# A change to a kernel

A Trainium2 kernel in raw Bass. Each change is traced through the code before it is run; then its result is given, and at the end why.

## The inputs

From the reference program:

~~~python
kernel_name = 'mk_gnn_resnorm_d1_gnn_r8_658456'
_drawn_inputs = setup_inputs
def setup_inputs(seed: int=0):
    np.random.seed(seed)
    _w = jnp.asarray
    def _rec_inputs():
        import jax
        import jax.numpy as jnp
        _gk = jax.random.key(seed)
        x = -0.0005121 + 1.001 * jax.random.normal(jax.random.fold_in(_gk, 1), (12500, 64), jnp.float32)
        src = jax.random.randint(jax.random.fold_in(_gk, 2), (400000,), 0, 12500, jnp.int32)
        dst = jnp.minimum((12500 * jax.random.uniform(jax.random.fold_in(_gk, 3), (400000,)) ** 2.0).astype(jnp.int32), 99999)
        _o = jnp.argsort(dst, stable=True)
        src = src[_o]
        dst = dst[_o]
        edge_attr_64 = -9.77346e-05 + 0.999888 * jax.random.normal(jax.random.fold_in(_gk, 12), (400000, 64), jnp.float32)
        return (x, src, dst, edge_attr_64)
    x, src, dst, edge_attr_64 = _rec_inputs()
    def _L0_gnn_setup():
        import jax, jax.numpy as jnp
        import numpy as np
        N_NODES = 6250
        N_EDGES = 100000
        NDIM_IN = 64
        EDIM = 64
        NDIM_OUT = 64
        key = jax.random.key(seed)
        ks = jax.random.split(key, 8)
        def xav(k, shape):
            fan_in, fan_out = (shape[0], shape[-1])
            std = np.sqrt(2.0) * np.sqrt(2.0 / (fan_in + fan_out))
            return jax.random.normal(k, shape, dtype=jnp.float32) * std
        return {'nfeats': jax.random.normal(ks[0], (N_NODES, NDIM_IN), dtype=jnp.float32), 'efeats': jax.random.normal(ks[1], (N_EDGES, EDIM), dtype=jnp.float32), 'W_ne': xav(ks[2], (NDIM_IN + EDIM, NDIM_OUT)), 'W_attn': xav(ks[3], (2 * NDIM_IN + EDIM, 1)), 'b_attn': jnp.zeros((1,), dtype=jnp.float32), 'W_out': xav(ks[4], (NDIM_IN + NDIM_OUT, NDIM_OUT)), 'src': jax.random.randint(ks[5], (N_EDGES,), 0, N_NODES, dtype=jnp.int64 if jax.config.jax_enable_x64 else jnp.int32), 'dst': jax.random.randint(ks[6], (N_EDGES,), 0, N_NODES, dtype=jnp.int64 if jax.config.jax_enable_x64 else jnp.int32)}
    _L0_gnn_all = _L0_gnn_setup()
    _L0_gnn_in = {k: v for k, v in _L0_gnn_all.items() if k in ('W_ne', 'W_attn', 'b_attn', 'W_out')}
    del _L0_gnn_all
    return {'x': x, 'src': src, 'dst': dst, 'edge_attr_64': edge_attr_64, 'L0_gnn_W_ne': _L0_gnn_in['W_ne'], 'L0_gnn_W_attn': _L0_gnn_in['W_attn'], 'L0_gnn_b_attn': _L0_gnn_in['b_attn'], 'L0_gnn_W_out': _L0_gnn_in['W_out']}
def setup_inputs(seed=0):
    import zlib
    import numpy as np
    out = dict(_drawn_inputs(seed))
    spreads = {}
    factors = {}
    for name, (base, spread) in spreads.items():
        noise = np.random.default_rng([zlib.crc32(name.encode()), seed]).standard_normal(out[name].shape)
        drawn = base * np.exp(spread * noise) if base else spread * noise
        out[name] = jnp.asarray(drawn.astype(out[name].dtype))
    for name, factor in factors.items():
        out[name] = (out[name] * factor).astype(out[name].dtype)
    return out
~~~

## The kernel

This version passes the check below.

~~~python
from contextlib import ExitStack
import concourse.bass as bass
from concourse import mybir
F32 = mybir.dt.float32
I32 = mybir.dt.int32
U32 = mybir.dt.uint32
ALU = mybir.AluOpType
ACT = mybir.ActivationFunctionType
AX = mybir.AxisListType.X
AXY = mybir.AxisListType.XY
P = 128
J = 8
ST = P * J
RING = 10
LAG = 2
LEAD = 3
AHEAD = 3
F = 64
XW = F + 1
LEADIN = 15
EF_AT = 529
ONE_PAST = EF_AT + 8 * F
SLOT = 1056
AW = 2 * XW
SLOPE = 0.01
EPS = 1e-5
FAR = 2.0 ** 48
UNSEEN = 1e24
KEEP = 1e30
TINY = 1e-30
CB = 14
def graph_attention(nc, x, src, dst, ef, w_ne, w_att, b_att, w_out, out):
    N, E = x.shape[0], src.shape[0]
    NB = -(-N // P)
    NL = N - (NB - 1) * P
    NT = -(-E // ST)
    JL = (E - (NT - 1) * ST) // P
    TURNS = (NT - 1) // RING
    PAIRS = NB // 2
    YT = YS = 7
    TC = -(-NT // P)
    OCT = NB // 8
    NR = NB - 8 * OCT
    assert TURNS * RING == NT - 1 and JL * P + (NT - 1) * ST == E and 4 < JL < J
    assert 0 < NR <= 4 and OCT >= 4 and OCT % 2 == 0 and E >= ST
    assert YT * YS == PAIRS and 2 * PAIRS == NB and YS <= RING and YT < TURNS - 1
    chunks = [(b, min(CB, NB - b)) for b in range(0, NB, CB)]
    ctx = ExitStack()
    with ctx:
        def sb(name, shape, dt=F32):
            return ctx.enter_context(nc.sbuf_tensor(name, shape, dt))
        def ps(name, shape, dt=F32):
            return ctx.enter_context(nc.psum_tensor(name, shape, dt))
        def sem(name):
            return ctx.enter_context(nc.semaphore(name))
        bounds_i = nc.dram_tensor("bounds_i", (TC * P, 2), I32, kind="Internal").ap()
        bounds_f = nc.dram_tensor("bounds_f", (TC * P, 2), F32, kind="Internal").ap()
        scores = nc.dram_tensor("scores", (2, ST), F32, kind="Internal").ap()
        ident = sb("ident", [P, P])
        pcol_i = sb("pcol_i", [P, 1], I32)
        pcol = sb("pcol", [P, 1])
        wcol_i = sb("wcol_i", [P, NB + 1], I32)
        wshift = sb("wshift", [P, NB + 1])
        wa = sb("wa", [P, 3 * F])
        ba = sb("ba", [P, 1])
        wne = sb("wne", [P, F])
        wneT = sb("wneT", [F, P])
        wo_xx = sb("wo_xx", [P, 2 * F])
        xs = sb("xs", [P, 2 * F])
        xsT = sb("xsT", [P, P])
        wo_z = sb("wo_z", [F, F])
        wz = sb("wz", [P, F])
        xt = sb("xt", [P, NB, F])
        y1 = sb("y1", [P, NB + 2, F])
        y0 = y1[:, 2:NB + 2, :]
        acc = sb("acc", [P, (NB + 1) * AW])
        accv = acc[:, :].rearrange("p (b f) -> p b f", f=AW)
        node = sb("node", [P, NB + 1, 3])
        V = sb("V", [P, LEADIN + RING * SLOT + (J - 1) * XW + 2 * (EF_AT - J + 1) - SLOT])
        Vs = V[:, LEADIN:LEADIN + RING * SLOT].rearrange("p (s w) -> p s w", w=SLOT)
        Vx = Vs[:, :, 0:J * XW].rearrange("p s (j w) -> p s j w", w=XW)
        Ve = Vs[:, :, EF_AT:EF_AT + J * F].rearrange("p s (j f) -> p s j f", f=F)
        srcs = sb("srcs", [P, RING, J], U32)
        dbc = sb("dbc", [P, 2, ST], I32)
        ubc = sb("ubc", [P, 2, ST])
        dnone = sb("dnone", [P, ST - JL * P], I32)
        trip = sb("trip", [1, TC * P * 2], I32)
        lowf = sb("lowf", [P, NT, 2])
        nidbias = sb("nidbias", [P, NT])
        half = sb("half", [P, NT, 2])
        keep = sb("keep", [P, NT, 2])
        low = sb("low", [P, TC, 2])
        low_i = sb("low_i", [P, TC, 4], I32)
        bi = sb("bi", [P, TC, 2], I32)
        bf = sb("bf", [P, TC, 2])
        prod = sb("prod", [P, J * 2 * F])
        u = sb("u", [P, 2, J])
        um = sb("um", [P, ST])
        e1 = sb("e1", [P, ST])
        zb = sb("zb", [P, ST])
        zT = dbc[:, :, :].bitcast(F32)
        pT = sb("pT", [P, 2, 512])
        nbias = sb("nbias", [P, 1])
        wnode = sb("wnode", [P, 3])
        slopes = sb("slopes", [P, 3])
        bounds = sb("bounds", [P, 3])
        cmax = sb("cmax", [P, 1])
        nn = sb("nn", [P, 1])
        ebias = sb("ebias", [P, 3])
        alpha = sb("alpha", [P, 2])
        picked = sb("picked", [P, 2, 3])
        rl = sb("rl", [P, NB])
        mean = sb("mean", [P, 8])
        var = sb("var", [P, NB])
        rstd = sb("rstd", [P, NB])
        raw = acc[:, :].bitcast(I32)
        dst_t = raw[:, 0:TC * ST].rearrange("p (c e) -> p c e", c=TC)
        psE = ps("psE", [P, ST])
        psS = ps("psS", [P, ST])
        psT = ps("psT", [P, 2, 512])
        psG = ps("psG", [P, 512])
        psM = ps("psM", [P, 512])
        wa_v = psM[:, 0:2 * F].rearrange("p (k f) -> p k f", f=F)
        xT_y = psM[:, P:2 * P]
        y_out = psM[:, 2 * P:3 * P]
        w_in = sem("w_in")
        x_in = [sem(f"x_in{c}") for c in range(len(chunks))]
        xr_in = sem("xr_in")
        dt_in = sem("dt_in")
        d_in = [sem(f"d_in{r}") for r in range(2)]
        u_in = [sem(f"u_in{r}") for r in range(2)]
        u_out = sem("u_out")
        idx_in = [sem(f"idx_in{s}") for s in range(RING)]
        ef_in = [sem(f"ef_in{s}") for s in range(RING)]
        h_in = [sem(f"h_in{s}") for s in range(RING)]
        bounds_out = sem("bounds_out")
        trip_in = sem("trip_in")
        lowf_in = sem("lowf_in")
        out_done = sem("out_done")
        pool_step = sem("pool_step")
        consts = sem("consts")
        dve_step = sem("dve_step")
        xpad = sem("xpad")
        dnone_set = sem("dnone_set")
        wo_cleared = sem("wo_cleared")
        wa_copied = sem("wa_copied")
        acc_cleared = sem("acc_cleared")
        bounds_ready = sem("bounds_ready")
        wt_ready = sem("wt_ready")
        wt_copied = sem("wt_copied")
        wz_ready = sem("wz_ready")
        wz_copied = sem("wz_copied")
        xs_ready = sem("xs_ready")
        y_ready = sem("y_ready")
        y_copied = sem("y_copied")
        v_free = [sem(f"v_free{s}") for s in range(RING)]
        sq_done = sem("sq_done")
        e_done = sem("e_done")
        mx_done = sem("mx_done")
        turned = sem("turned")
        pt = [sem("pt0"), sem("pt1")]
        merged = sem("merged")
        node_set = sem("node_set")
        wn0 = sem("wn0")
        prod_done = sem("prod_done")
        cmax_done = sem("cmax_done")
        nbias_done = sem("nbias_done")
        bounds_done = sem("bounds_done")
        nn_done = sem("nn_done")
        ebias_done = sem("ebias_done")
        added = sem("added")
        rescaled = sem("rescaled")
        alpha_done = sem("alpha_done")
        u_done = sem("u_done")
        all_merged = sem("all_merged")
        rl_ready = sem("rl_ready")
        h_ready = sem("h_ready")
        z_turned = sem("z_turned")
        z_copied = sem("z_copied")
        o_ready = sem("o_ready")
        o_read = sem("o_read")
        cen_done = sem("cen_done")
        relu_done = sem("relu_done")
        sum_done = sem("sum_done")
        sq_ready = sem("sq_ready")
        sq_summed = sem("sq_summed")
        var_done = sem("var_done")
        std_ready = sem("std_ready")
        rstd_done = sem("rstd_done")
        rows_ready = sem("rows_ready")
        def freed(s, k):
            return k + (1 if s == RING - 1 else 0)
        def width(o):
            return 8 if not isinstance(o, int) or 0 <= o < OCT else NR if o == OCT else 0
        def octets(octet, late):
            for o in range(OCT + 1 + late):
                octet(o, o % 2)
        block = ctx.enter_context(nc.Block())
        def edge_rows(dram, t):
            return dram[bass.ds(t * ST, ST)] if not isinstance(t, int) else dram[t * ST:(t + 1) * ST]
        @block.sync
        def _(sp):
            full = NT - 1
            def load_src(t, s):
                sp.dma_start(srcs[:, s, :], edge_rows(src, t).rearrange("(p j) -> p j", j=J).bitcast(U32)).then_inc(idx_in[s], 16)
            def load_ef(t, s):
                sp.dma_start(Ve[:, s, :, :], (ef[bass.ds(t * ST, ST), :]).rearrange("(p j) f -> p j f", j=J)).then_inc(ef_in[s], 16)
            def load_dst(t, r):
                sp.dma_start(dbc[:, r, :], edge_rows(dst, t).rearrange("(a e) -> a e", a=1).broadcast_to((P, ST))).then_inc(d_in[r], 16)
            def store_scores(n, r):
                sp.wait_ge(u_done, n + 1)
                sp.dma_start(scores[r, :].rearrange("(p j) -> p j", j=J), u[:, r, :]).then_inc(u_out, 16)
            def spread_scores(n, r):
                sp.wait_ge(u_out, 16 * n + 16)
                sp.dma_start(ubc[:, r, :], scores[r:r + 1, :].broadcast_to((P, ST))).then_inc(u_in[r], 16)
            for s in range(2):
                load_src(s, s)
            sp.dma_start(wa[:, :], w_att.rearrange("a b -> b a").broadcast_to((P, 3 * F))).then_inc(w_in, 16)
            sp.dma_start(ba[:, :], b_att.rearrange("(a b) -> a b", a=1).broadcast_to((P, 1))).then_inc(w_in, 16)
            sp.dma_start(wne[:, :], w_ne[:, :]).then_inc(w_in, 16)
            sp.dma_start(wo_z[:, :], w_out[F:2 * F, :]).then_inc(w_in, 16)
            for s in range(2, RING):
                load_src(s, s)
            sp.wait_ge(wo_cleared, 1)
            for i in range(2):
                sp.dma_start(wo_xx[i * F:(i + 1) * F, i * F:(i + 1) * F], w_out[0:F, :]).then_inc(w_in, 16)
            for s in range(3):
                load_ef(s, s)
            for r in range(2):
                load_dst(r, r)
            sp.wait_ge(bounds_ready, 2)
            sp.dma_start(bounds_i.rearrange("(c p) k -> p c k", p=P), bi[:, :, :]).then_inc(bounds_out, 16)
            sp.dma_start(bounds_f.rearrange("(c p) k -> p c k", p=P), bf[:, :, :]).then_inc(bounds_out, 16)
            for s in range(3, 6):
                load_ef(s, s)
            sp.wait_ge(bounds_out, 32)
            sp.dma_start(trip[:, :], bounds_i.rearrange("t k -> (t k)").rearrange("(a b) -> a b", a=1)).then_inc(trip_in, 16)
            sp.dma_start(lowf[:, :, :], bounds_f[0:NT, :].rearrange("t k -> (t k)").rearrange("(a b) -> a b", a=1).broadcast_to((P, NT * 2)).rearrange("p (t k) -> p t k", k=2)).then_inc(lowf_in, 16)
            for n in range(2):
                store_scores(n, n)
                spread_scores(n, n)
            for s in range(6, RING):
                load_ef(s, s)
            for n in range(2, LEAD):
                store_scores(n, n % 2)
                load_dst(n, n % 2)
                spread_scores(n, n % 2)
            def step(k, s):
                t, n, r = RING * k + s, RING * k + (s - RING + LEAD), (s + LEAD) % 2
                store_scores(n, r)
                load_dst(n, r)
                spread_scores(n, r)
                if not isinstance(k, int) or s + AHEAD < RING:
                    ahead = (s + AHEAD) % RING
                    sp.wait_ge(h_in[ahead], 16 * J * (k + (1 if s + AHEAD >= RING else 0)))
                    load_src(t + AHEAD, ahead)
                sp.wait_ge(v_free[s], freed(s, k))
                load_ef(t, s)
            for s in range(AHEAD):
                sp.wait_ge(h_in[s], 16 * J)
                load_src(RING + s, s)
            with sp.Fori(1, TURNS - 1) as k:
                for s in range(RING):
                    step(k, s)
            for s in range(RING):
                if s == RING - AHEAD:
                    sp.wait_ge(h_in[0], 16 * J * TURNS)
                    sp.dma_start(srcs[:, 0, 0:JL], src[full * ST:E].rearrange("(p j) -> p j", j=JL).bitcast(U32)).then_inc(idx_in[0], 16)
                step(TURNS - 1, s)
            for s in range(RING - LEAD):
                n = full - RING + LEAD + s
                store_scores(n, n % 2)
                load_dst(n, n % 2)
                spread_scores(n, n % 2)
                if s == 0:
                    sp.wait_ge(v_free[0], TURNS)
                    sp.dma_start(Ve[:, 0, 0:JL, :], ef[full * ST:E, :].rearrange("(p j) f -> p j f", j=JL)).then_inc(ef_in[0], 16)
            sp.wait_ge(u_done, full + 1)
            sp.dma_start(scores[full % 2, 0:JL * P].rearrange("(p j) -> p j", j=JL), u[:, full % 2, 0:JL]).then_inc(u_out, 16)
            sp.wait_ge(dnone_set, 1)
            sp.dma_start(dbc[:, full % 2, 0:JL * P], dst[full * ST:E].rearrange("(a e) -> a e", a=1).broadcast_to((P, JL * P))).then_inc(d_in[full % 2], 16)
            sp.dma_start(dbc[:, full % 2, JL * P:ST], dnone[:, :]).then_inc(d_in[full % 2], 16)
            spread_scores(full, full % 2)
            for o in range(OCT):
                sp.wait_ge(rows_ready, o + 1)
                sp.dma_start(out[o * 8 * P:(o + 1) * 8 * P, :].rearrange("(b p) f -> p b f", p=P), y0[:, 8 * o:8 * o + 8, :]).then_inc(out_done, 16)
            sp.wait_ge(rows_ready, OCT + 1)
            n = NR - 1
            outs = OCT + 1
            if n:
                sp.dma_start(out[8 * OCT * P:(NB - 1) * P, :].rearrange("(b p) f -> p b f", p=P), y0[:, 8 * OCT:NB - 1, :]).then_inc(out_done, 16)
                outs += 1
            sp.dma_start(out[(NB - 1) * P:N, :], y0[0:NL, NB - 1, :]).then_inc(out_done, 16)
            sp.wait_ge(out_done, 16 * outs)
        @block.gpsimd
        def _(pool):
            step = 0
            nc.gpsimd.memset(ident[:, :], 0.0).then_inc(pool_step, 1)
            step += 1
            pool.wait_ge(pool_step, step)
            nc.gpsimd.affine_select(out=ident[:, :], in_=ident[:, :], compare_op=ALU.not_equal, fill=1.0, base=0,
                                    pattern=[[-1, P]], channel_multiplier=1).then_inc(pool_step, 1)
            step += 1
            nc.gpsimd.iota(pcol_i[:, :], pattern=[[0, 1]], base=0, channel_multiplier=1).then_inc(consts, 1)
            nc.gpsimd.iota(wcol_i[:, :], pattern=[[1, NB + 1]], base=0, channel_multiplier=0).then_inc(consts, 1)
            def gather(s, n):
                for j in range(n):
                    nc.gpsimd.indirect_dma_start(Vx[:, s, j, 1:XW], None, x[:, :],
                                                 bass.IndirectOffsetOnAxis(ap=srcs[:, s, j:j + 1], axis=0)).then_inc(h_in[s], 16)
            for s in range(RING):
                pool.wait_ge(idx_in[s], 16)
                gather(s, J)
            if TURNS > 1:
                arrived = pool.alloc_register("arrived")
                behind = pool.alloc_register("behind")
                with pool.Fori(1, TURNS) as k:
                    pool.reg_mov(arrived, 16 * k + 16)
                    indices = pool.snap(arrived)
                    pool.reg_mov(behind, k + 1)
                    passed = pool.snap(behind)
                    for s in range(RING):
                        pool.wait_ge(pool_step, 2)
                        pool.wait_ge(idx_in[s], indices)
                        pool.wait_ge(v_free[s], k if s < RING - 1 else passed)
                        gather(s, J)
            pool.wait_ge(idx_in[0], 16 * TURNS + 16)
            pool.wait_ge(v_free[0], TURNS)
            gather(0, JL)
        @block.scalar
        def _(act):
            full = NT - 1
            for c in range(TC):
                n = min(P, full - c * P)
                if n > 0:
                    act.dma_start(dst_t[0:n, c, :], dst[c * ST * P:c * ST * P + n * ST].rearrange("(p e) -> p e", e=ST)).then_inc(dt_in, 16)
            pl = full - (TC - 1) * P
            act.dma_start(dst_t[pl:pl + 1, TC - 1, :], dst[E - ST:E].rearrange("(p e) -> p e", e=ST)).then_inc(dt_in, 16)
            for c, (b, n) in enumerate(chunks):
                last = b + n == NB
                m = n - 1 if last else n
                if last:
                    act.wait_ge(xpad, 1)
                if m:
                    act.dma_start(xt[:, b:b + m, 0:F], x[b * P:(b + m) * P, :].rearrange("(b p) f -> p b f", p=P)).then_inc(x_in[c], 16)
                if last:
                    act.dma_start(xt[0:NL, NB - 1, 0:F], x[(NB - 1) * P:N, :]).then_inc(xr_in, 16)
            act.wait_ge(w_in, 16 * 6)
            nc.scalar.copy(wa_v, wa[:, :].rearrange("p (k f) -> p k f", f=F)[:, 0:3:2, :]).then_inc(wa_copied, 1)
            act.wait_ge(wt_ready, 1)
            nc.scalar.copy(wneT[:, :], psG[0:F, 0:P]).then_inc(wt_copied, 1)
            act.wait_ge(wz_ready, 1)
            nc.scalar.copy(wz[:, :], psG[:, P:P + F]).then_inc(wz_copied, 1)
            for c, (b, n) in enumerate(chunks):
                if n > 1 or b + n < NB:
                    act.wait_ge(x_in[c], 16)
            act.wait_ge(xr_in, 16)
            def y_pair(n):
                act.wait_ge(y_ready, n + 2)
                nc.scalar.copy(xsT[:, :], xT_y)
                nc.scalar.copy(y1[:, bass.ds(2 * n, 2), :].rearrange("p b f -> p (b f)"), y_out).then_inc(y_copied, 1)
            def x_pair(n):
                nc.scalar.copy(xs[:, :], xt[:, bass.ds(2 * n, 2), :].rearrange("p b f -> p (b f)")).then_inc(xs_ready, 1)
            act.sem_inc(y_copied, 1)
            g = act.alloc_register("g_act")
            coming = [act.alloc_register(f"coming_count_act{i}") for i in range(RING)]
            act.reg_mov(g, 1)
            def weights_out(i):
                act.wait_ge(turned, g)
                nc.scalar.copy(pT[:, i, :], psT[:, i, :]).then_inc(pt[i], 1)
            def supertile(k, s, ahead):
                t = RING * k + s
                windows = act.snap(coming[s], min_val=1, max_val=NB)
                if ahead:
                    act.wait_ge(d_in[s % 2], 16 * (RING // 2 * k + s // 2) + 16)
                else:
                    act.wait_ge(d_in[s % 2], 16 * (t // 2) + 32)
                with act.Fori(0, windows) as w:
                    act.wait_ge(lowf_in, 16)
                    nc.scalar.activation(nbias[:, :], nidbias[:, bass.ds(t, 1)], ACT.Identity, bias=wshift[:, bass.ds(w, 1)]).then_inc(nbias_done, 1)
                    act.wait_ge(nbias_done, g)
                    nc.scalar.activation(psS[:, :], dbc[:, s % 2, :], ACT.Square, bias=nbias[:, 0:1], scale=FAR).then_inc(sq_done, 1)
                    weights_out(0)
                    weights_out(1)
                    act.wait_ge(nn_done, g)
                    nc.scalar.activation(ebias[:, :], wnode[:, :], ACT.Identity, bias=nn[:, 0:1], scale=-1.0).then_inc(ebias_done, 1)
                    act.wait_ge(ebias_done, g)
                    nc.scalar.activation(psE[:, :], um[:, :], ACT.Exp, bias=ebias[:, 1:2], scale=SLOPE)
                    nc.scalar.activation(zb[:, :], um[:, :], ACT.Exp, bias=ebias[:, 0:1]).then_inc(e_done, 1)
                    act.wait_ge(rescaled, g)
                    nc.scalar.activation(alpha[:, :], half[:, bass.ds(t, 1), :].rearrange("p a k -> p (a k)"), ACT.Exp, scale=ebias[:, 2:3]).then_inc(alpha_done, 1)
                    act.reg_add(g, g, 1)
            def counts(k):
                act.load(coming, trip[0:1, bass.ds(2 * RING * k, 2 * RING)].rearrange("a (t k) -> a t k", k=2)[:, :, 1])
            act.wait_ge(trip_in, 16)
            act.wait_ge(node_set, 1)
            with act.Fori(0, YT) as k:
                counts(k)
                for s in range(RING):
                    if s < YS:
                        x_pair(YS * k + s)
                    supertile(k, s, True)
                    if s < YS:
                        y_pair(YS * k + s)
            with act.Fori(YT, TURNS) as k:
                counts(k)
                for s in range(RING):
                    supertile(k, s, True)
            act.wait_ge(y_ready, PAIRS + 2)
            nc.scalar.copy(y1[:, NB:NB + 2, :].rearrange("p b f -> p (b f)"), y_out).then_inc(y_copied, 1)
            act.load(coming[0:1], trip[0:1, 2 * NT - 1:2 * NT])
            supertile(TURNS, 0, False)
            weights_out(0)
            weights_out(1)
            act.sem_inc(z_copied, 2)
            act.sem_inc(h_ready, 2)
            def octet(o, par):
                w, w1, w2, w3 = width(o), width(o - 1), width(o - 2), width(o - 3)
                for i in range(-(-w // 4)):
                    m = min(4, w - 4 * i)
                    act.wait_ge(z_turned, 2 * o + i + 5)
                    if i == 0:
                        act.wait_ge(o_ready, o + 1)
                    nc.scalar.copy(zT[:, par, 512 * i:512 * i + m * P], psT[:, i, 0:m * P]).then_inc(z_copied, 1)
                if w3:
                    blk3 = bass.ds(8 * (o - 3), w3)
                    act.wait_ge(var_done, o - 2)
                    nc.scalar.activation(rstd[:, blk3], var[:, blk3], ACT.Sqrt).then_inc(std_ready, 1)
                if w1:
                    if o == 1:
                        act.wait_ge(rl_ready, 1)
                    act.wait_ge(o_ready, o + 2)
                    for j in range(w1):
                        last = nc.scalar.mul((zb, e1)[par][:, j * F:(j + 1) * F], psE[:, (1 - par) * 512 + j * F:(1 - par) * 512 + (j + 1) * F],
                                             rl[:, 8 * (o - 1) + j:8 * (o - 1) + j + 1])
                    last.then_inc(h_ready, 1)
                if w2:
                    act.wait_ge(cen_done, o - 1)
                    nc.scalar.activation(ubc[:, par, 0:w2 * F].rearrange("p (b f) -> p b f", f=F), y0[:, bass.ds(8 * (o - 2), w2), :],
                                         ACT.Square).then_inc(sq_ready, 1)
            octets(octet, 3)
        @block.vector
        def _(dve):
            steps = [0]
            def step(ins):
                steps[0] += 1
                ins.then_inc(dve_step, 1)
                dve.wait_ge(dve_step, steps[0])
            nc.vector.memset(wo_xx[:, :], 0.0).then_inc(wo_cleared, 1)
            nc.vector.memset(xt[:, NB - 1, :], 0.0).then_inc(xpad, 1)
            nc.vector.memset(dnone[:, :], -P).then_inc(dnone_set, 1)
            nc.vector.memset(Vx[:, :, :, 0:1], 1.0)
            nc.vector.memset(Vs[:, :, ONE_PAST:ONE_PAST + 1], 0.0)
            nc.vector.memset(node[:, :, 2:3], UNSEEN)
            nc.vector.memset(node[:, NB:NB + 1, 0:2], 0.0)
            nc.vector.memset(alpha[:, :], 1.0)
            nc.vector.memset(slopes[:, 0:1], -1.0)
            nc.vector.memset(slopes[:, 1:2], -SLOPE)
            nc.vector.memset(slopes[:, 2:3], 0.0)
            nc.vector.memset(low[:, :, :], 0.0)
            nc.vector.memset(xsT[:, :], 0.0)
            step(nc.vector.memset(u[:, :, :], 0.0))
            nc.vector.memset(acc[:, TC * ST:], 0.0).then_inc(acc_cleared, 1)
            def dot(b, n, w, dest):
                step(nc.vector.tensor_tensor(prod[:, 0:n * F].rearrange("p (b f) -> p b f", f=F), xt[:, b:b + n, 0:F],
                                             wa[:, w * F:(w + 1) * F].unsqueeze(1).broadcast_to((P, n, F)), ALU.mult))
                return nc.vector.tensor_reduce(dest, prod[:, 0:n * F].rearrange("p (b f) -> p b f", f=F), AX, ALU.add)
            loads = sum(1 for c in range(TC) if min(P, NT - 1 - c * P) > 0) + 1
            dve.wait_ge(dt_in, 16 * loads)
            for c in range(TC):
                n = min(P, NT - c * P)
                step(nc.vector.tensor_reduce(low[0:n, c, 0:1], dst_t[0:n, c, :], AX, ALU.min))
                step(nc.vector.tensor_reduce(low[0:n, c, 1:2], dst_t[0:n, c, :], AX, ALU.max))
            step(nc.vector.tensor_copy(low_i[:, :, 0:2], low[:, :, :]))
            step(nc.vector.tensor_scalar(low_i[:, :, 2:3], low_i[:, :, 0:1], P - 1, None, ALU.bitwise_and))
            step(nc.vector.tensor_tensor(low[:, :, 1:2], low[:, :, 1:2], low[:, :, 0:1], ALU.subtract))
            step(nc.vector.tensor_copy(low_i[:, :, 3:4], low[:, :, 1:2]))
            step(nc.vector.tensor_scalar(low_i[:, :, 3:4], low_i[:, :, 3:4], 7, None, ALU.arith_shift_right))
            step(nc.vector.tensor_scalar(low_i[:, :, 1:2], low_i[:, :, 0:1], 7, None, ALU.arith_shift_right))
            nc.vector.tensor_copy(bi[:, :, 0:1], low_i[:, :, 1:2])
            nc.vector.tensor_scalar(bi[:, :, 1:2], low_i[:, :, 3:4], 1.0, None, ALU.add).then_inc(bounds_ready, 1)
            nc.vector.tensor_copy(bf[:, :, 1:2], low_i[:, :, 2:3])
            nc.vector.tensor_scalar(bf[:, :, 0:1], low_i[:, :, 1:2], float(P), None, ALU.mult).then_inc(bounds_ready, 1)
            dve.wait_ge(w_in, 16 * 6)
            for c, (b, n) in enumerate(chunks):
                if n > 1 or b + n < NB:
                    dve.wait_ge(x_in[c], 16)
                if b + n == NB:
                    dve.wait_ge(xr_in, 16)
                step(dot(b, n, 1, node[:, b:b + n, 0]))
            step(nc.vector.tensor_scalar(node[:, 0:NB, 0], node[:, 0:NB, 0], ba[:, 0:1], -1.0, ALU.add, ALU.mult))
            step(nc.vector.tensor_scalar(node[:, 0:NB, 1], node[:, 0:NB, 0], SLOPE, None, ALU.mult))
            def edge_product(s):
                for k, rows in enumerate((Vx[:, s, :, 1:XW], Ve[:, s, :, :])):
                    last = nc.vector.tensor_tensor(prod[:, k * J * F:(k + 1) * J * F].rearrange("p (j f) -> p j f", f=F), rows,
                                                   wa_v[:, k:k + 1, :].broadcast_to((P, J, F)), ALU.mult)
                return last
            def edge_score(i):
                return nc.vector.tensor_reduce(u[:, i, :], prod[:, :].rearrange("p (k j f) -> p j k f", k=2, f=F), AXY, ALU.add)
            dve.wait_ge(wa_copied, 1)
            for s in range(2):
                dve.wait_ge(ef_in[s], 16)
                dve.wait_ge(h_in[s], 16 * J)
                step(edge_product(s))
                edge_score(s).then_inc(u_done, 1)
                dve.wait_ge(u_done, s + 1)
            nc.vector.memset(acc[:, 0:TC * ST], 0.0).then_inc(acc_cleared, 1)
            dve.wait_ge(consts, 2)
            step(nc.vector.tensor_copy(pcol[:, :], pcol_i[:, :]))
            step(nc.vector.tensor_copy(wshift[:, :], wcol_i[:, :]))
            step(nc.vector.tensor_scalar(wshift[:, :], wshift[:, :], -P * FAR, None, ALU.mult))
            dve.wait_ge(lowf_in, 16)
            step(nc.vector.tensor_scalar(half[:, :, 1], lowf[:, :, 1], pcol[:, 0:1], None, ALU.is_gt))
            step(nc.vector.tensor_scalar(half[:, :, 0], half[:, :, 1], -1.0, 1.0, ALU.mult, ALU.add))
            step(nc.vector.scalar_tensor_tensor(nidbias[:, :], half[:, :, 1], float(P), lowf[:, :, 0], ALU.mult, ALU.add))
            step(nc.vector.tensor_scalar(nidbias[:, :], nidbias[:, :], pcol[:, 0:1], -FAR, ALU.add, ALU.mult))
            step(nc.vector.tensor_scalar(keep[:, :, :], half[:, :, :], -KEEP, KEEP, ALU.mult, ALU.add))
            dve.wait_ge(wz_copied, 1)
            nc.vector.memset(psG[:, :], 0.0)
            nc.vector.memset(psE[:, :], 0.0)
            step(nc.vector.memset(zb[:, :], 0.0))
            step(nc.vector.memset(psT[:, :, :], 0.0))
            dve.sem_inc(turned, 1)
            dve.sem_inc(e_done, 1)
            dve.sem_inc(alpha_done, 1)
            dve.sem_inc(prod_done, 2)
            dve.wait_ge(acc_cleared, 2)
            dve.sem_inc(node_set, 1)
            dve.wait_ge(trip_in, 16)
            g = dve.alloc_register("g_dve")
            tile_of = [dve.alloc_register(f"t_{i}_before") for i in range(LAG + 1)]
            block_of = [dve.alloc_register(f"b_{i}_before") for i in range(LAG + 1)]
            scored = dve.alloc_register("scored")
            produced = dve.alloc_register("produced")
            coming_block = [dve.alloc_register(f"coming_block{i}") for i in range(RING)]
            coming_count = [dve.alloc_register(f"coming_count{i}") for i in range(RING)]
            dve.reg_mov(g, 1)
            for i in range(LAG + 1):
                dve.reg_mov(tile_of[i], 0)
                dve.reg_mov(block_of[i], 0)
            shares = psS[:, 0:2 * AW].rearrange("p (k w) -> p k w", k=2)
            def offsets():
                return (dve.snap(block_of[0], min_val=0, max_val=NB - 1), dve.snap(tile_of[2], min_val=0, max_val=NT - 1),
                        dve.snap(block_of[2], min_val=0, max_val=NB - 1), dve.snap(block_of[1], min_val=0, max_val=NB - 1))
            def weigh():
                dve.wait_ge(e_done, g)
                nc.vector.tensor_tensor(e1[:, :], zb[:, :], psE[:, :], ALU.max).then_inc(mx_done, 1)
            def share_out(tb):
                dve.wait_ge(turned, g)
                nc.vector.tensor_tensor(shares, psG[:, 0:AW].unsqueeze(1).broadcast_to((P, 2, AW)),
                                        half[:, bass.ds(tb, 1), :].rearrange("p a k -> p (a k)").unsqueeze(2).broadcast_to((P, 2, AW)), ALU.mult).then_inc(merged, 1)
            def merge(bb):
                dve.wait_ge(merged, g)
                nc.vector.tensor_tensor(accv[:, bass.ds(bb, 2), :], accv[:, bass.ds(bb, 2), :], shares, ALU.add).then_inc(added, 1)
            def rescale(bb):
                dve.wait_ge(added, g)
                nc.vector.tensor_tensor(accv[:, bass.ds(bb, 2), :], accv[:, bass.ds(bb, 2), :], alpha[:, :].unsqueeze(2).broadcast_to((P, 2, AW)), ALU.mult).then_inc(rescaled, 1)
            def pass_on():
                for i in range(LAG, 0, -1):
                    dve.reg_mov(tile_of[i], tile_of[i - 1])
                    dve.reg_mov(block_of[i], block_of[i - 1])
                dve.reg_add(block_of[0], block_of[0], 1)
                dve.reg_add(g, g, 1)
            def supertile(k, s, left, y_steps=None):
                t = RING * k + s
                s2, k2 = (s + 2) % RING, k + (s + 2) // RING
                r = s % 2
                dve.reg_mov(block_of[0], coming_block[s])
                dve.reg_mov(tile_of[0], t)
                dve.reg_mov(scored, 16 * (RING // 2 * k + s // 2) + 16)
                with dve.Fori(0, coming_count[s]):
                    b, tb, bb, bb1 = offsets()
                    ts = bass.ds(t, 1)
                    weigh()
                    dve.wait_ge(node_set, g)
                    nc.vector.tensor_tensor(picked[:, :, :], node[:, bass.ds(b, 2), :],
                                            half[:, ts, :].rearrange("p a k -> p (a k)").unsqueeze(2).broadcast_to((P, 2, 3)), ALU.mult).then_inc(wn0, 1)
                    dve.wait_ge(wn0, g)
                    nc.vector.tensor_tensor(wnode[:, :], picked[:, 0, :], picked[:, 1, :], ALU.add)
                    dve.wait_ge(lowf_in, 16)
                    dve.wait_ge(u_in[r], scored)
                    dve.wait_ge(sq_done, g)
                    nc.vector.tensor_tensor_reduce(out=um[:, :], in0=ubc[:, r, :], in1=psS[:, :], scale=1.0, scalar=-3e38,
                                                   op0=ALU.subtract, op1=ALU.max, accum_out=cmax[:, :]).then_inc(cmax_done, 1)
                    dve.wait_ge(cmax_done, g)
                    nc.vector.scalar_tensor_tensor(bounds[:, :], slopes[:, :], cmax[:, 0:1], wnode[:, :], ALU.mult, ALU.add).then_inc(bounds_done, 1)
                    dve.wait_ge(bounds_done, g)
                    nc.vector.tensor_reduce(nn[:, :], bounds[:, :], AX, ALU.min).then_inc(nn_done, 1)
                    dve.wait_ge(nn_done, g)
                    nc.vector.scalar_tensor_tensor(node[:, bass.ds(b, 2), 2], keep[:, ts, :].rearrange("p a k -> p (a k)"), nn[:, 0:1], node[:, bass.ds(b, 2), 2],
                                                   ALU.add, ALU.min).then_inc(node_set, 1)
                    share_out(tb)
                    merge(bb)
                    rescale(bb1)
                    pass_on()
                if left >= 2:
                    done = t + 3 if isinstance(t, int) else produced
                    dve.wait_ge(ef_in[s2], 16 * k2 + 16)
                    if not isinstance(t, int):
                        dve.reg_mov(produced, t + 3)
                    dve.wait_ge(h_in[s2], 16 * J * k2 + 16 * (J if left != 2 else JL))
                    if y_steps is not None:
                        dve.wait_ge(y_ready, y_steps + 1)
                    edge_product(s2).then_inc(prod_done, 1)
                    dve.wait_ge(prod_done, done)
                    edge_score(r).then_inc(u_done, 1)
                    dve.wait_ge(u_done, done)
            def counts(k):
                dve.load([r for pair in zip(coming_block, coming_count) for r in pair], trip[0:1, bass.ds(2 * RING * k, 2 * RING)])
            with dve.Fori(0, YT) as k:
                counts(k)
                for s in range(RING):
                    supertile(k, s, RING, YS * k + min(s, YS))
            with dve.Fori(YT, TURNS - 1) as k:
                counts(k)
                for s in range(RING):
                    supertile(k, s, RING, PAIRS + 1 if s == 0 else None)
            counts(TURNS - 1)
            for s in range(RING):
                supertile(TURNS - 1, s, RING - s)
            dve.load([coming_block[0], coming_count[0]], trip[0:1, 2 * NT - 2:2 * NT])
            supertile(TURNS, 0, 0)
            b, tb, bb, bb1 = offsets()
            weigh()
            dve.wait_ge(alpha_done, g)
            share_out(tb)
            merge(bb)
            rescale(bb1)
            pass_on()
            b, tb, bb, bb1 = offsets()
            share_out(tb)
            merge(bb)
            dve.wait_ge(added, g)
            dve.sem_inc(all_merged, 1)
            step(nc.vector.tensor_scalar(rl[:, :], accv[:, 0:NB, 0], TINY, None, ALU.max))
            nc.vector.reciprocal(rl[:, :], rl[:, :]).then_inc(rl_ready, 1)
            dve.sem_inc(o_read, 2)
            dve.wait_ge(y_copied, PAIRS + 2)
            def octet(o, par):
                w, w1, w2 = width(o), width(o - 1), width(o - 2)
                if w:
                    rows = y0[:, bass.ds(8 * o, w), :]
                    prodv = prod[:, 0:w * F].rearrange("p (b f) -> p b f", f=F)
                    dve.wait_ge(h_ready, o + 3)
                    nc.vector.tensor_tensor(rows, rows, (e1, zb)[par][:, 0:w * F].rearrange("p (b f) -> p b f", f=F), ALU.add).then_inc(o_read, 1)
                if w1:
                    blk1 = bass.ds(8 * (o - 1), w1)
                    dve.wait_ge(sq_ready, o)
                    nc.vector.tensor_reduce(var[:, blk1], ubc[:, 1 - par, 0:w1 * F].rearrange("p (b f) -> p b f", f=F), AX, ALU.add).then_inc(sq_summed, 1)
                if w:
                    dve.wait_ge(o_read, o + 3)
                    nc.vector.scalar_tensor_tensor(prodv, rows, 0.0, xt[:, bass.ds(8 * o, w), 0:F], ALU.max, ALU.add).then_inc(relu_done, 1)
                if w1:
                    dve.wait_ge(sq_summed, o)
                    nc.vector.tensor_scalar(var[:, blk1], var[:, blk1], 1.0 / F, EPS, ALU.mult, ALU.add).then_inc(var_done, 1)
                if w:
                    dve.wait_ge(relu_done, o + 1)
                    nc.vector.tensor_reduce(mean[:, 0:w], prodv, AX, ALU.add).then_inc(sum_done, 1)
                if w2:
                    blk2 = bass.ds(8 * (o - 2), w2)
                    dve.wait_ge(std_ready, o - 1)
                    nc.vector.reciprocal(rstd[:, blk2], rstd[:, blk2]).then_inc(rstd_done, 1)
                if w:
                    dve.wait_ge(sum_done, o + 1)
                    nc.vector.scalar_tensor_tensor(rows, mean[:, 0:w].unsqueeze(2).broadcast_to((P, w, F)), -1.0 / F, prodv, ALU.mult, ALU.add).then_inc(cen_done, 1)
                if w2:
                    dve.wait_ge(rstd_done, o - 1)
                    nc.vector.tensor_tensor(y0[:, blk2, :], y0[:, blk2, :], rstd[:, blk2].unsqueeze(2).broadcast_to((P, w2, F)), ALU.mult).then_inc(rows_ready, 1)
            octets(octet, 2)
        @block.tensor
        def _(pe):
            pe.wait_ge(pool_step, 2)
            pe.wait_ge(w_in, 16 * 6)
            nc.tensor.transpose(psG[0:F, 0:P], wne[:, :], ident[:, :]).then_inc(wt_ready, 1)
            pe.wait_ge(wt_copied, 1)
            nc.tensor.matmul(psG[:, P:P + F], wneT[:, :], wo_z[:, :], start=True, stop=True).then_inc(wz_ready, 1)
            def y_turn():
                nc.tensor.transpose(xT_y, xs[:, :], ident[:, :])
            def y_multiply():
                return nc.tensor.matmul(y_out, xsT[:, :], wo_xx[:, :], start=True, stop=True)
            def y_pair(n):
                pe.wait_ge(xs_ready, n + 1)
                pe.wait_ge(y_copied, n + 1)
                y_turn()
                y_multiply().then_inc(y_ready, 1)
            g = pe.alloc_register("g_pe")
            coming = [pe.alloc_register(f"coming_pe{i}") for i in range(RING)]
            pe.reg_mov(g, 2)
            pe.sem_inc(y_ready, 1)
            def turn(i, n):
                for j in range(4 * i, min(n, 4 * i + 4)):
                    last = nc.tensor.transpose(psT[:, i, (j - 4 * i) * P:(j - 4 * i + 1) * P],
                                               e1[:, 0:n * P].rearrange("q (p j) -> q j p", j=n)[:, j, :], ident[:, :])
                return last
            def multiply(i, s, n):
                for j in range(4 * i, min(n, 4 * i + 4)):
                    last = nc.tensor.matmul(psG[:, 0:AW], pT[:, i, (j - 4 * i) * P:(j - 4 * i + 1) * P],
                                            V[:, LEADIN + s * SLOT + XW * j:LEADIN + s * SLOT + XW * j + 2 * (EF_AT - j)].rearrange("p (k w) -> p k w", k=2)[:, :, 0:XW],
                                            start=(j == 0), stop=(j == n - 1))
                return last
            def counts(k):
                pe.load(coming, trip[0:1, bass.ds(2 * RING * k, 2 * RING)].rearrange("a (t k) -> a t k", k=2)[:, :, 1])
            def window(s, n):
                pe.wait_ge(mx_done, g)
                turn(0, n)
                turn(1, n).then_inc(turned, 1)
                pe.wait_ge(merged, g)
                pe.wait_ge(pt[0], g)
                multiply(0, s, n)
                pe.wait_ge(pt[1], g)
                multiply(1, s, n)
                pe.reg_add(g, g, 1)
            def supertile(t, s, ahead):
                with pe.Fori(0, coming[s]):
                    window(s, J if ahead else JL)
                if not isinstance(t, int):
                    pe.sem_inc(v_free[(s - 1) % RING], 1)
            pe.wait_ge(trip_in, 16)
            with pe.Fori(0, YT) as k:
                counts(k)
                for s in range(RING):
                    if s < YS:
                        pe.wait_ge(prod_done, RING * k + s + 3)
                        y_pair(YS * k + s)
                    supertile(RING * k + s, s, True)
            pe.wait_ge(y_copied, PAIRS + 1)
            pe.wait_ge(prod_done, RING * YT + 2)
            y_multiply().then_inc(y_ready, 1)
            with pe.Fori(YT, TURNS) as k:
                counts(k)
                for s in range(RING):
                    supertile(RING * k + s, s, True)
            pe.load(coming[0:1], trip[0:1, 2 * NT - 1:2 * NT])
            supertile(NT - 1, 0, False)
            nc.tensor.transpose(psT[:, 0, 0:P], ident[:, :], ident[:, :]).then_inc(turned, 1)
            pe.sem_inc(z_turned, 4)
            pe.sem_inc(o_ready, 2)
            def octet(o, par):
                w, w1 = width(o), width(o - 1)
                if o == 0:
                    pe.wait_ge(all_merged, 1)
                for i in range(-(-w // 4)):
                    pe.wait_ge(z_copied, 2 * o + i + 1)
                    m = min(4, w - 4 * i)
                    for j in range(m):
                        last = nc.tensor.transpose(psT[:, i, j * P:(j + 1) * P], accv[:, 8 * o + 4 * i + j, 1:1 + 2 * F], ident[:, :])
                    last.then_inc(z_turned, 1)
                if w1:
                    pe.wait_ge(h_ready, o)
                    for i in range(-(-w1 // 4)):
                        pe.wait_ge(z_copied, 2 * o + i + 1)
                        for j in range(4 * i, min(w1, 4 * i + 4)):
                            last = nc.tensor.matmul(psE[:, (1 - par) * 512 + j * F:(1 - par) * 512 + (j + 1) * F], zT[:, 1 - par, j * P:(j + 1) * P],
                                                    wz[:, :], start=True, stop=True)
                    last.then_inc(o_ready, 1)
            octets(octet, 1)
_INS = ['x', 'src', 'dst', 'edge_attr_64', 'L0_gnn_W_ne', 'L0_gnn_W_attn', 'L0_gnn_b_attn', 'L0_gnn_W_out']
_OUTS = [((12500, 64), 'float32')]
def kernel(**inputs):
    import numpy as _np
    import concourse.bacc as _bacc
    from concourse import mybir as _mybir
    from concourse.bass_utils import run_bass_kernel_spmd as _run
    nc = _bacc.Bacc("TRN2", target_bir_lowering=False, num_devices=1)
    arrays, args = {}, []
    for name in _INS:
        a = _np.ascontiguousarray(inputs[name])
        arrays[f"in_{name}_dram"] = a
        args.append(nc.dram_tensor(f"in_{name}_dram", a.shape, _mybir.dt.from_np(a.dtype), kind="ExternalInput").ap())
    for i, (shape, dtype) in enumerate(_OUTS):
        dt = _mybir.dt.from_np(_np.dtype(dtype))
        args.append(nc.dram_tensor(f"out_{i}_dram", shape, dt, kind="ExternalOutput").ap())
    graph_attention(nc, *args)
    r = _run(nc, [arrays], core_ids=[0])
    return r.results[0]["out_0_dram"]
~~~

## The check

Each version is built for the chip and then run in the instruction-level simulator with its race detector on. The run must end, and the outputs must be finite and agree with the reference within bounds. A version can fail by a data race, a semaphore race, a deadlock, NaN or inf, wrong values, a read of memory that it has not written, or a refusal by the build. The simulator fills memory that was never written with NaN and refuses most reads of bytes that still belong to an earlier tile. The race detector takes semaphore waits and drains, with what follows from them, as order. Queue order serves between TensorE's matmuls and transposes, except in the row-tile case below; on another engine it does not order a compute instruction's write after an earlier compute instruction's read, whatever the distance. It also counts as data races, when nothing orders them, two engines on one PSUM bank and 32-partition quadrant, reads included; two matmuls from different row tiles of one tiling mode into one bank and quadrant; and two Pool instructions in which different Q7 cores both read or both write the same 16 partitions, the cores being counted from each operand's start partition. A wait on an engine's compute instruction covers its earlier compute instructions. Most reads of SBUF or PSUM bytes last written under another tensor's name are refused, padding included.

## Change 1, to the kernel above

~~~diff
--- before.py
+++ after.py
@@ -175,6 +175,7 @@
         all_merged = sem("all_merged")
         rl_ready = sem("rl_ready")
         h_ready = sem("h_ready")
+        half_ready = sem("half_ready")
         z_turned = sem("z_turned")
         z_copied = sem("z_copied")
         o_ready = sem("o_ready")
@@ -326,6 +327,19 @@
             pool.wait_ge(idx_in[0], 16 * TURNS + 16)
             pool.wait_ge(v_free[0], TURNS)
             gather(0, JL)
+            pool.wait_ge(y_copied, PAIRS + 2)
+            def octet(o, par):
+                w, w3 = width(o), width(o - 3)
+                if w:
+                    rows = y0[:, 8 * o:8 * o + w, :]
+                    pool.wait_ge(h_ready, o + 3)
+                    pool.wait_ge(half_ready, o + 3)
+                    nc.gpsimd.tensor_tensor(rows, rows, (e1, zb)[par][:, 0:w * F].rearrange("p (b f) -> p b f", f=F), ALU.add).then_inc(o_read, 1)
+                if w3:
+                    blk3 = slice(8 * (o - 3), 8 * (o - 3) + w3)
+                    pool.wait_ge(rstd_done, o - 2)
+                    nc.gpsimd.tensor_tensor(y0[:, blk3, :], y0[:, blk3, :], rstd[:, blk3].unsqueeze(2).broadcast_to((P, w3, F)), ALU.mult).then_inc(rows_ready, 1)
+            octets(octet, 3)
         @block.scalar
         def _(act):
             full = NT - 1
@@ -429,7 +443,7 @@
                     if o == 1:
                         act.wait_ge(rl_ready, 1)
                     act.wait_ge(o_ready, o + 2)
-                    for j in range(w1):
+                    for j in range(min(4, w1)):
                         last = nc.scalar.mul((zb, e1)[par][:, j * F:(j + 1) * F], psE[:, (1 - par) * 512 + j * F:(1 - par) * 512 + (j + 1) * F],
                                              rl[:, 8 * (o - 1) + j:8 * (o - 1) + j + 1])
                     last.then_inc(h_ready, 1)
@@ -635,37 +649,42 @@
             nc.vector.reciprocal(rl[:, :], rl[:, :]).then_inc(rl_ready, 1)
             dve.sem_inc(o_read, 2)
             dve.wait_ge(y_copied, PAIRS + 2)
+            dve.sem_inc(half_ready, 2)
+            dve.wait_ge(rl_ready, 1)
             def octet(o, par):
-                w, w1, w2 = width(o), width(o - 1), width(o - 2)
+                w, w1, w2, w3 = width(o), width(o - 1), width(o - 2), width(o - 3)
+                rows1 = y0[:, bass.ds(8 * (o - 1), w1), :] if w1 else None
+                prodv = prod[:, 0:w1 * F].rearrange("p (b f) -> p b f", f=F) if w1 else None
                 if w:
-                    rows = y0[:, bass.ds(8 * o, w), :]
-                    prodv = prod[:, 0:w * F].rearrange("p (b f) -> p b f", f=F)
-                    dve.wait_ge(h_ready, o + 3)
-                    nc.vector.tensor_tensor(rows, rows, (e1, zb)[par][:, 0:w * F].rearrange("p (b f) -> p b f", f=F), ALU.add).then_inc(o_read, 1)
-                if w1:
-                    blk1 = bass.ds(8 * (o - 1), w1)
-                    dve.wait_ge(sq_ready, o)
-                    nc.vector.tensor_reduce(var[:, blk1], ubc[:, 1 - par, 0:w1 * F].rearrange("p (b f) -> p b f", f=F), AX, ALU.add).then_inc(sq_summed, 1)
-                if w:
-                    dve.wait_ge(o_read, o + 3)
-                    nc.vector.scalar_tensor_tensor(prodv, rows, 0.0, xt[:, bass.ds(8 * o, w), 0:F], ALU.max, ALU.add).then_inc(relu_done, 1)
-                if w1:
-                    dve.wait_ge(sq_summed, o)
-                    nc.vector.tensor_scalar(var[:, blk1], var[:, blk1], 1.0 / F, EPS, ALU.mult, ALU.add).then_inc(var_done, 1)
-                if w:
-                    dve.wait_ge(relu_done, o + 1)
-                    nc.vector.tensor_reduce(mean[:, 0:w], prodv, AX, ALU.add).then_inc(sum_done, 1)
+                    dve.wait_ge(o_ready, o + 3)
+                    m = w - 4
+                    if m > 0:
+                        nc.vector.tensor_tensor((e1, zb)[par][:, 4 * F:w * F].rearrange("p (b f) -> p b f", f=F),
+                                                psS[:, par * 512 + 4 * F:par * 512 + w * F].rearrange("p (b f) -> p b f", f=F),
+                                                rl[:, 8 * o + 4:8 * o + w].unsqueeze(2).broadcast_to((P, m, F)), ALU.mult).then_inc(half_ready, 1)
+                    else:
+                        dve.sem_inc(half_ready, 1)
                 if w2:
                     blk2 = bass.ds(8 * (o - 2), w2)
-                    dve.wait_ge(std_ready, o - 1)
-                    nc.vector.reciprocal(rstd[:, blk2], rstd[:, blk2]).then_inc(rstd_done, 1)
-                if w:
-                    dve.wait_ge(sum_done, o + 1)
-                    nc.vector.scalar_tensor_tensor(rows, mean[:, 0:w].unsqueeze(2).broadcast_to((P, w, F)), -1.0 / F, prodv, ALU.mult, ALU.add).then_inc(cen_done, 1)
+                    dve.wait_ge(sq_ready, o - 1)
+                    nc.vector.tensor_reduce(var[:, blk2], ubc[:, par, 0:w2 * F].rearrange("p (b f) -> p b f", f=F), AX, ALU.add).then_inc(sq_summed, 1)
+                if w1:
+                    dve.wait_ge(o_read, o + 2)
+                    nc.vector.scalar_tensor_tensor(prodv, rows1, 0.0, xt[:, bass.ds(8 * (o - 1), w1), 0:F], ALU.max, ALU.add).then_inc(relu_done, 1)
                 if w2:
-                    dve.wait_ge(rstd_done, o - 1)
-                    nc.vector.tensor_tensor(y0[:, blk2, :], y0[:, blk2, :], rstd[:, blk2].unsqueeze(2).broadcast_to((P, w2, F)), ALU.mult).then_inc(rows_ready, 1)
-            octets(octet, 2)
+                    dve.wait_ge(sq_summed, o - 1)
+                    nc.vector.tensor_scalar(var[:, blk2], var[:, blk2], 1.0 / F, EPS, ALU.mult, ALU.add).then_inc(var_done, 1)
+                if w1:
+                    dve.wait_ge(relu_done, o)
+                    nc.vector.tensor_reduce(mean[:, 0:w1], prodv, AX, ALU.add).then_inc(sum_done, 1)
+                if w3:
+                    blk3 = bass.ds(8 * (o - 3), w3)
+                    dve.wait_ge(std_ready, o - 2)
+                    nc.vector.reciprocal(rstd[:, blk3], rstd[:, blk3]).then_inc(rstd_done, 1)
+                if w1:
+                    dve.wait_ge(sum_done, o)
+                    nc.vector.scalar_tensor_tensor(rows1, mean[:, 0:w1].unsqueeze(2).broadcast_to((P, w1, F)), -1.0 / F, prodv, ALU.mult, ALU.add).then_inc(cen_done, 1)
+            octets(octet, 3)
         @block.tensor
         def _(pe):
             pe.wait_ge(pool_step, 2)
@@ -746,10 +765,11 @@
                     last.then_inc(z_turned, 1)
                 if w1:
                     pe.wait_ge(h_ready, o)
+                    pe.wait_ge(half_ready, o)
                     for i in range(-(-w1 // 4)):
                         pe.wait_ge(z_copied, 2 * o + i + 1)
                         for j in range(4 * i, min(w1, 4 * i + 4)):
-                            last = nc.tensor.matmul(psE[:, (1 - par) * 512 + j * F:(1 - par) * 512 + (j + 1) * F], zT[:, 1 - par, j * P:(j + 1) * P],
+                            last = nc.tensor.matmul((psE, psS)[i][:, (1 - par) * 512 + j * F:(1 - par) * 512 + (j + 1) * F], zT[:, 1 - par, j * P:(j + 1) * P],
                                                     wz[:, :], start=True, stop=True)
                     last.then_inc(o_ready, 1)
             octets(octet, 1)
~~~

### Trace

1. Hunks in order.
- A semaphore `half_ready` is added.
- Pool gains an epilogue after `gather(0, JL)`. It does the in-place add on `y0` from `e1`/`zb`, incrementing `o_read`, and the in-place multiply of `y0` by `rstd`, incrementing `rows_ready`.
- ACT scales only the first `min(4, w1)` blocks out of `psE`.
- DVE loses those two `y0` operations. It gains the scaling of blocks 4..7 from `psS` into `e1`/`zb`, and its statistics slip by one octet (`octets(octet, 3)`).
- PE waits on `half_ready` too, and sends group i=1 to `psS`.

2. Constants: N=12500 gives NB=98, OCT=12, NR=2. NT=391, JL=5, TURNS=39, PAIRS=49. Tiles q=0..11 have width 8 and tile 12 has width 2. `octets(octet, 3)` runs o=0..15, so `width(o - 3)` reaches tile 12 at o=15. Negative arguments give 0.

3. Which bank holds what? PE at octet o handles q=o-1 and writes offset `(1 - par) * 512 + j * F`, which is bank parity(q). j=0..3 go to `psE` and j=4..7 to `psS` columns 256..511 of that bank. DVE at octet q reads `psS[:, par * 512 + 4 * F:par * 512 + w * F]`, the same bank and columns. For tile 12 only i=0 exists, so `m = -2` and DVE takes the `sem_inc` branch. ACT writes columns 0:2F and Pool reads exactly `0:w * F` = 2F. All bytes read are written.

4. Does DVE read `psS` after the matmul? `o_ready` starts at 2 and tile q makes it q+3. DVE waits `o + 3`, and the increment sits on the last matmul, with the earlier ones before it. The opposite direction: PE at tile q waits `h_ready >= q+1` and `half_ready >= q+1`. Both start at 2, so tiles up to q-2 have been read, and q-2 is the last user of that bank. At q=2 that is value 3, meaning tile 0 is read. The two engines never share a bank and quadrant at once.

5. Who used `psS` before octet 1? ACT wrote it with `Square`, awaited through `sq_done`. DVE wrote and read `shares`; the last merge is awaited by `dve.wait_ge(added, g)` before `all_merged`, which PE awaits at o=0. That closes the first write.

6. `e1`/`zb` as destination. Tile q goes to e1 when q is even, both in DVE `(e1, zb)[par]` at o=q and in ACT `(zb, e1)[par]` at o=q+1. First use of e1 by DVE at o=0: the last PE transpose of e1 was awaited by `turned` in `share_out`. Zb's last reader is DVE's `weigh`, with a later wait on DVE's own `added`. ACT comes after `rl_ready`.

7. Pool now reads them, so is reuse held? DVE writing tile o needs Pool's add of o-2: in octet o-1 it waited `o_read >= o+1`, and 2+(o-1) adds covers tiles 0..o-2. ACT writing tile q at octet q+1 needs the add of q-2. In ACT octet q, `cen_done >= q-1` covers cen of tile q-2, and DVE issued that cen after waiting for that tile's `o_read`. At q=2, ACT octet 2 waited `cen_done >= 1`, tile 0. Both hold.

8. Pool's add of tile o waits `h_ready >= o+3` and `half_ready >= o+3`, both exactly tile o. `y0` comes from ACT's copies: `y_copied` totals 1+49+1=51 = `PAIRS + 2`, which Pool awaits. Operands are fp32 SBUF, all at partition 0, so no PSUM operand reaches Pool and each Q7 core keeps its own partitions.

9. Semaphores with two sources: `o_read` gets 2 from DVE and the rest from Pool. Pool's first increment needs `half_ready >= 3`, reached only by DVE's octet 0 product, issued after `dve.sem_inc(o_read, 2)`. Could the sequencer increment of `half_ready` at o=12 overtake the product of o=11? In between, DVE waited `relu_done >= 11` from a later DVE instruction, which covers the product. The Trainium skill warns that a sequencer increment is not a completion signal, yet here that wait supplies completion. `rows_ready` comes from Pool alone, and `half_ready` from DVE alone.

10. DVE statistics for tile q at octet q+1: `o_read >= o+2` = q+3 is the add. `relu_done >= o`, `sum_done >= o`, and `sq_summed >= o-1` for tile o-2 match their counts. `ubc[:, par]` for tile o-2 has the parity with which ACT wrote it at octet o. ACT rewrites that half at octet o+2 after `var_done >= o`, tile o-1, later than the read.

11. Write after read on `prod` and `mean`: cen of tile o-2 reads both in octet o-1, and octet o rewrites them. Queue order would not do, and the old self-wait after the add is gone. The replacement is `dve.wait_ge(sq_ready, o - 1)`: ACT's square of tile o-2 waited `cen_done >= o-1`, the very cen. At o=2 it is tile 0, and at o=13 it is `sq_ready >= 12`, tile 11. The order is kept. First use of `prod` follows the awaited `edge_score`.

12. Pool's multiply of tile o-3 waits `rstd_done >= o-2`, the reciprocal of that tile. That reciprocal follows `std_ready`, `var_done` and `sq_ready`, so ACT's square has read `y0`. It also follows cen on DVE through that square. SP's store awaits `rows_ready >= q+1`, up to 13, and Pool delivers 13.

13. Can the new chain lock? Walk octet o=5. PE needs tiles up to 2 scaled, and copies of octet 4. ACT needs var of tile 2 (DVE octet 4), `o_ready` 7 (PE octet 5), then cen of tile 3 (DVE octet 4). DVE octet 4 needs PE octet 5's matmul, the square of tile 2 (ACT octet 4), and the add of tile 3. That add needs ACT octet 4's scaling and Pool's multiply of tile 0 before it (`rstd_done` 1, DVE octet 3). Std of tile 1 is from ACT octet 4. ACT octet 4 needs only DVE octet 3, so the dependence descends. Tail: ACT o=15 needs `var_done >= 13`, from DVE o=14. DVE o=15 needs `std_ready >= 13`, and Pool o=15 needs `rstd_done >= 13`. No cycle.

14. `rl`: DVE awaits `rl_ready` before its new reads. The DVE product has one PSUM input, and its output is SBUF. ACT's `zT` reuse still follows `o_ready` on the final matmul.

15. The arithmetic is regrouped by engine only, so values should hold. The riskiest new access is the overwrite of `prod` in the relu step, closed by `dve.wait_ge(sq_ready, o - 1)`. Next is Pool reading `e1`/`zb`, closed by `o_read` and `cen_done`. No fault was found, so the forecast is a pass.

Verdict before the run: it passes the check (chance of passing: 90 in 100).

### Result

The version passed the check. It also gave the right result on a Trainium2 chip.

## Why change 1 passed

A near version failed with a data race:

~~~text
RaceCondition: Single-core race (core 0)
READ(rl) without proper synchronization with prior op WRITE(rl) which is DVE instruction #5544, but this READ is only synchronized with DVE instructions through #5543.
Prior Instruction I-5696 : DVE Reciprocal wait:S[dve_step]>=44 out=[dt.float32@rl_set:[[98, 128], [1, 98]]] in=[dt.float32@rl_set:[[98, 128], [1, 98]]]  update:S[rl_ready]++1
Current Instruction I-5701 : DVE TensorTensor wait:S[o_ready]>=3 out=[dt.float32@e1_set+256:[[1024, 128], [1, 256]]] in=[dt.float32@psE_set+256:[[1024, 128], [1, 256]], dt.float32@rl_set+4:[[98, 128], [1, 4], [0, 64]]] op=AluOpType.mult  update:S[half_ready]++1
~~~

From that version to this one:

~~~diff
--- before.py
+++ after.py
@@ -651,4 +651,5 @@
             dve.wait_ge(y_copied, PAIRS + 2)
             dve.sem_inc(half_ready, 2)
+            dve.wait_ge(rl_ready, 1)
             def octet(o, par):
                 w, w1, w2, w3 = width(o), width(o - 1), width(o - 2), width(o - 3)
@@ -660,5 +661,5 @@
                     if m > 0:
                         nc.vector.tensor_tensor((e1, zb)[par][:, 4 * F:w * F].rearrange("p (b f) -> p b f", f=F),
-                                                psE[:, par * 512 + 4 * F:par * 512 + w * F].rearrange("p (b f) -> p b f", f=F),
+                                                psS[:, par * 512 + 4 * F:par * 512 + w * F].rearrange("p (b f) -> p b f", f=F),
                                                 rl[:, 8 * o + 4:8 * o + w].unsqueeze(2).broadcast_to((P, m, F)), ALU.mult).then_inc(half_ready, 1)
                     else:
@@ -769,5 +770,5 @@
                         pe.wait_ge(z_copied, 2 * o + i + 1)
                         for j in range(4 * i, min(w1, 4 * i + 4)):
-                            last = nc.tensor.matmul(psE[:, (1 - par) * 512 + j * F:(1 - par) * 512 + (j + 1) * F], zT[:, 1 - par, j * P:(j + 1) * P],
+                            last = nc.tensor.matmul((psE, psS)[i][:, (1 - par) * 512 + j * F:(1 - par) * 512 + (j + 1) * F], zT[:, 1 - par, j * P:(j + 1) * P],
                                                     wz[:, :], start=True, stop=True)
                     last.then_inc(o_ready, 1)
~~~

The easiest break was DVE's new read of `rl` in the scaling product. DVE writes `rl` with `nc.vector.reciprocal(rl[:, :], rl[:, :])`, and before the change only ACT read it in the epilogue, after its own `act.wait_ge(rl_ready, 1)`. Now `dve.wait_ge(rl_ready, 1)` orders the write before DVE's own read.

The near version lacks that line. Its message names the pair: Reciprocal I-5696 writes `rl`, and TensorTensor I-5701 reads it while synchronized with DVE only through #5543, one short of #5544. Its wait `o_ready>=3` does not cover the reciprocal. The deciding rule, from the message and the check, is that DVE queue order does not make a same-engine read-after-write safe. The VectorE page agrees and measured stale reads on trn2.

The near version also left both halves of a tile in one `psE` bank, read by ACT and DVE at unordered times. The PSUM page calls two engines on one bank and quadrant a collision, reads included. Here `(psE, psS)[i]` gives DVE its own bank. That the old layout would be reported is likely but not run, since the `rl` race stopped it first. Reuse of `psS` is held by `pe.wait_ge(half_ready, o)`.

The trace in hindsight. The forecast was right. Step 14 closes the near version's actual fault in one line. Steps 3 and 4 place the halves in `psE` and `psS` and test PE against the readers, but never put ACT's read against DVE's as a question.

Step 13 has false words: "Pool's multiply of tile 0 before it". Pool adds tile 3 first in octet 3 and multiplies tile 0 after; before the add of tile 3 it has multiplied nothing. Also "ACT octet 4 needs only DVE octet 3" is false: it also waits `o_ready` 6, from PE octet 4. The dependence still descends, so no cycle follows.

The pass settles, for the simulator, the `prod` reuse through `sq_ready` and the `half_ready` counts; the chip run gave right values.

To carry over. When part of an elementwise step moves to the engine that produced one of its operands, check that a wait or an explicit drain orders this engine's read after its own producing instruction. Where two engines then split the reading of a matmul result, check that their halves lie in different PSUM banks or different 32-partition quadrants, or that a wait orders the two reads.
